# A change to a kernel

A Trainium2 kernel in Tile. Each change is traced through the code before it is run; then its result is given, and at the end why.

## The kernel

This version passes the check below. Lines that stand in the diff are not repeated here, as marked.

~~~python
from collections import deque
from contextlib import ExitStack
import concourse.bass as bass
import concourse.tile as tile
from concourse import mybir
# ... lines 6 to 11 stand in the diff
PSUM = bass.MemoryType.PSUM
P = 128
LN_EPS = 1e-5
EPS = 1e-6
NH = 16
# ... lines 17 to 22 stand in the diff
    ctx: ExitStack,
    tc: tile.TileContext,
    x: bass.AP,
    W_attn: bass.AP,
    b_attn: bass.AP,
    W_proj: bass.AP,
    b_proj: bass.AP,
    score_gain: bass.AP,
    gate_w: bass.AP,
    gate_b: bass.AP,
    w1: bass.AP,
    b1: bass.AP,
    w2: bass.AP,
    b2: bass.AP,
    wg: bass.AP,
    bg: bass.AP,
    w3: bass.AP,
    b3: bass.AP,
    out: bass.AP,
):
    nc = tc.nc
    B, T, C = x.shape
    E, _, F = w1.shape
    NT = B * T
    TB = T // P
    NTB = NT // P
# ... lines 49 to 59 stand in the diff
    ident = const.tile([P, P], F32, name="ident")
    make_identity(nc, ident)
    causal = const.tile([P, CH], F32, name="causal")
    nc.gpsimd.memset(causal, 1.0)
    nc.gpsimd.affine_select(
        out=causal, in_=causal, compare_op=ALU.is_ge, fill=0.0,
        base=0, pattern=[[1, CH]], channel_multiplier=-1,
    )
    hmask = const.tile([P, NH], F32, name="hmask")
    nc.gpsimd.memset(hmask, 1.0)
    for base, step in ((0, -D), (D - 1, D)):
        nc.gpsimd.affine_select(
            out=hmask, in_=hmask, compare_op=ALU.is_ge, fill=0.0,
            base=base, pattern=[[step, NH]], channel_multiplier=1 if step < 0 else -1,
        )
    rmask = const.tile([P, NR], F32, name="rmask")
    nc.vector.tensor_reduce(rmask, hmask.rearrange("p (g r) -> p r g", r=NR), AX.X, ALU.add)
    first = const.tile([P, E], F32, name="first")
    for e in range(E):
# ... lines 79 to 89 stand in the diff
    nc.scalar.dma_start(bp, b_proj.partition_broadcast(P))
    gain = const.tile([P, 1], F32, name="gain")
    nc.scalar.dma_start(gain, score_gain.partition_broadcast(P))
    gb = const.tile([P, E], F32, name="gb")
    nc.scalar.dma_start(gb, gate_b.partition_broadcast(P))
    Wp = const.tile([P, C], F32, name="Wp")
    nc.scalar.dma_start(Wp, W_proj)
    gw = const.tile([P, E], F32, name="gw")
# ... lines 98 to 142 stand in the diff
            for i in range(TB):
                nc.vector.bn_stats(st[:, i, :], xt[:, t0 + i, :])
                nc.vector.bn_aggr(mv[:, i, :], st[:, i, :])
            rstd = ln.tile([P, TB], F32, tag="rstd", name=f"rstd_{b}")
# ... lines 147 to 181 stand in the diff
            nc.vector.tensor_reduce(kmean, ksum, AX.X, ALU.add)
            nc.vector.tensor_scalar_mul(kmean, kmean, 1.0 / T)
            nc.vector.tensor_scalar(kT, kT, kmean, None, ALU.subtract)
            rotate(kR, kT)
            km[b], kmR[b] = [], []
            for to, src, tag in ((km[b], kT, "n"), (kmR[b], kR, "r")):
                for r in range(NR):
                    m = kpool.tile([P, T], F32, tag="km", name=f"km{tag}_{b}_{r}")
                    nc.scalar.activation(m, src, AF.Copy, scale=rmask[:, r : r + 1])
                    to.append(m)
            V[b] = vpool.tile([P, TB, VW], F32, tag="V", name=f"V_{b}")
            nc.gpsimd.memset(V[b], 1.0)
# ... lines 194 to 202 stand in the diff
                    nc.vector.tensor_tensor(
                        V[b][:, c * CB + i, : NH * (D + 1)].rearrange("p (h e) -> p h e", e=D + 1)[:, :, 0:D],
                        pv[:, i * P : (i + 1) * P].rearrange("p (h d) -> p h d", d=D),
                        bv.rearrange("p (h d) -> p h d", d=D),
                        ALU.add,
                    )
        chunks = [(b, c) for b in range(B) for c in range(NC)]
        def pass1():
            n_tiles = 0
            for b, c in chunks:
                a = small.tile([P, CB, NH], F32, tag="asum", name=f"asum_{b}_{c}")
                for i in range(CB):
                    q = slice((c * CB + i) * P, (c * CB + i + 1) * P)
                    for r in range(NR):
                        for g0 in range(2):
                            tiles = [pair(f"s1_{n_tiles + m}") for m in range(2)]
                            for m, g in enumerate((g0, g0 + 2)):
                                for k in range(NC):
                                    w = g if k == 0 else g ^ 1
                                    rows = slice(32 * w, 32 * w + 32)
                                    keys = km[b][r] if k == 0 else kmR[b][r]
                                    nc.tensor.matmul(
                                        tiles[m][:, k, :],
                                        (qT[b] if k == 0 else qR[b])[rows, q],
                                        keys[rows, k * CH : (k + 1) * CH],
                                        start=True, stop=True,
                                    )
                            for m, g in enumerate((g0, g0 + 2)):
                                h = g * NR + r
                                to = a[:, i, h : h + 1]
                                t = tiles[m].rearrange("p k n -> p (k n)")
                                if n_tiles % 3 == 2:
                                    nc.scalar.activation(t, t, AF.Abs, accum_out=to)
                                else:
                                    nc.vector.tensor_reduce(to, t, AX.X, ALU.add, apply_absolute_value=True)
                                n_tiles += 1
                        if (i, r) == (CB - 1, NR - 1):
                            scaled_queries(b, c, a)
                        yield
        scaled = set()
        qS = {}
        def scaled_queries(b, c, a):
            mad = small.tile([P, CB, NH], F32, tag="mad", name=f"mad_{b}_{c}")
            nc.vector.tensor_scalar(mad, a, 1.0 / T, EPS, ALU.mult, ALU.add)
            nc.vector.reciprocal(mad, mad)
            f = small.tile([P, CB, NH, D], F32, tag="f", name=f"f_{b}_{c}", bufs=1)
            nc.vector.tensor_scalar_mul(
                f.rearrange("p i h d -> p (i h) d"),
                mad.rearrange("p i h -> p (i h)").unsqueeze(2).to_broadcast([P, CB * NH, D]),
                gain,
            )
            pf = bank(f"pf_{b}_{c}")
            for i in range(CB):
                nc.tensor.transpose(
                    pf[:, i * P : (i + 1) * P], f[:, i, :, :].rearrange("p h d -> p (h d)"), ident
                )
            qS[b, c] = small.tile([P, CH], F32, tag="qS", name=f"qS_{b}_{c}")
            nc.vector.tensor_tensor(qS[b, c], pf, qT[b][:, c * CH : (c + 1) * CH], ALU.mult)
            scaled.add((b, c))
        later = deque()
        clock = [0]
        def after(steps, fn):
            later.append((clock[0] + steps, fn))
        def tick():
            clock[0] += 1
            for _ in range(len(later)):
                due, fn = later.popleft()
                if due <= clock[0]:
                    fn()
                else:
                    later.append((due, fn))
        def values(b, c, r, jg, us):
            acc = bank(f"av_{b}_{c}_{r}_{jg}")
            for dj in range(CB):
                off = dj * P if jg == c else 0
                for g in range(4):
                    h0 = (g * NR + r) * (D + 1)
                    nc.tensor.matmul(
                        acc[32 * g : 32 * g + 32, off:CH],
                        V[b][:, jg * CB + dj, h0 : h0 + 32],
                        us[dj][g // 2][:, g % 2, : CH - off],
                        start=(dj == 0), stop=(dj == CB - 1),
                    )
            if jg == 0:
                ys[b, c, r] = small.tile([P, CH], F32, tag="ys", name=f"ys_{b}_{c}_{r}")
                nc.scalar.copy(ys[b, c, r], acc)
            else:
                nc.vector.tensor_tensor(ys[b, c, r], acc, ys[b, c, r], ALU.add)
            if jg == c:
                after(1, lambda: normalize(b, c, r))
        def normalize(b, c, r):
            pt = bank(f"py_{b}_{c}_{r}").rearrange("p (i g e) -> p i g e", i=CB, g=4)
            y = ys.pop((b, c, r))
            for i in range(CB):
                nc.tensor.transpose(
                    pt[:, i, :, :].rearrange("p g e -> p (g e)"), y[:, i * P : (i + 1) * P], ident
                )
            rs = small.tile([P, CB, 4], F32, tag="rs", name=f"rs_{b}_{c}_{r}")
            nc.vector.tensor_scalar_add(rs, pt[:, :, :, D], EPS)
            nc.vector.reciprocal(rs, rs)
            if r == 0:
                yt[b, c] = small.tile([P, CB, C], F32, tag="yt", name=f"yt_{b}_{c}")
            nc.vector.tensor_tensor(
                yt[b, c].rearrange("p i (g q d) -> p i g q d", g=4, q=NR)[:, :, :, r, :],
                pt[:, :, :, 0:D],
                rs.unsqueeze(3).to_broadcast([P, CB, 4, D]),
                ALU.mult,
            )
# ... lines 311 to 328 stand in the diff
            for b, c in chunks:
                for r in range(NR):
                    for jg in range(c + 1):
                        us = []
                        for dj in range(CB):
                            j = jg * CB + dj
                            off = dj * P if jg == c else 0
                            w = CH - off
                            yield (b, c), w
                            us.append([])
                            tiles = [pair(f"s2_{n_tiles + m}") for m in range(2)]
                            for g in range(4):
                                rows = slice(32 * g, 32 * g + 32)
                                nc.tensor.matmul(
                                    tiles[g // 2][:, g % 2, off:CH],
                                    km[b][r][rows, j * P : (j + 1) * P],
                                    qS[b, c][rows, off:CH],
                                    start=True, stop=True,
                                )
                            for m in range(2):
                                t = tiles[m][:, :, off:CH]
                                u = upool.tile([P, 2, CH], F32, tag="u", name=f"u_{n_tiles}")
                                uw = u[:, :, :w]
                                if jg == c:
                                    nc.vector.scalar_tensor_tensor(
                                        uw, t, 0.0, causal[:, :w].unsqueeze(1).to_broadcast([P, 2, w]),
                                        ALU.max, ALU.mult,
                                    )
                                else:
                                    nc.scalar.activation(uw, t, AF.Relu)
                                nc.scalar.activation(uw, uw, AF.Square)
                                if not tail[0]:
                                    nc.gpsimd.tensor_tensor(uw, uw, uw, ALU.mult)
                                elif n_tiles % 4:
                                    nc.vector.tensor_tensor(uw, uw, uw, ALU.mult)
                                else:
                                    nc.scalar.activation(uw, uw, AF.Square)
# ... lines 366 to 383 stand in the diff
                prepare(n // PER_B + 1)
            while w is not None and done + w <= (n - LAG) / N1 * W2 and unit in scaled:
# ... lines 386 to 513 stand in the diff
    "L0_ffn_wg", "L0_ffn_bg", "L0_ffn_w3", "L0_ffn_b3",
]
_OUTS = [((4, 1024, 128), "float32")]
def kernel(**inputs):
    import numpy as _np
    import concourse.bacc as _bacc
    import concourse.tile as _tile
    from concourse import mybir as _mybir
    from concourse.bass_utils import run_bass_kernel_spmd as _run
    nc = _bacc.Bacc("TRN2", target_bir_lowering=False, num_devices=1)
    arrays, args = {}, []
    for name in _INS:
        a = _np.ascontiguousarray(inputs[name])
        arrays[f"in_{name}_dram"] = a
        args.append(nc.dram_tensor(f"in_{name}_dram", a.shape, _mybir.dt.from_np(a.dtype), kind="ExternalInput").ap())
    for i, (shape, dtype) in enumerate(_OUTS):
        dt = _mybir.dt.from_np(_np.dtype(dtype))
        args.append(nc.dram_tensor(f"out_{i}_dram", shape, dt, kind="ExternalOutput").ap())
    with _tile.TileContext(nc) as tc:
        layer_kernel(tc, *args)
    r = _run(nc, [arrays], core_ids=[0])
    got = tuple(r.results[0][f"out_{i}_dram"] for i in range(len(_OUTS)))
    return got[0]
~~~

## The check

Each version is built for the chip and then run in the instruction-level simulator with its race detector on. The run must end, and the outputs must be finite and agree with the reference within bounds. A version can fail by a data race, a semaphore race, a deadlock, NaN or inf, wrong values, a read of memory that it has not written, or a refusal by the build. The simulator fills memory that was never written with NaN and refuses most reads of bytes that still belong to an earlier tile. Tile gives a tile its slot at its first write; tiles of one tag take their slots in the order in which the code first writes them, while other ready work may be reordered; a deadlock over slots is found when the kernel is built.

## Change 1, to the kernel above

~~~diff
--- before.py
+++ after.py
@@ -6,6 +6,8 @@
 from concourse.masks import make_identity
 from concourse._compat import with_exitstack
 F32 = mybir.dt.float32
+I32 = mybir.dt.int32
+U32 = mybir.dt.uint32
 AF = mybir.ActivationFunctionType
 ALU = mybir.AluOpType
 AX = mybir.AxisListType
@@ -17,6 +19,7 @@
 D = 8
 NR = 4
 CH = 512
+TS = 256
 VW = NH * (D + 1) + 24
 @with_exitstack
 def layer_kernel(
@@ -49,11 +52,12 @@
     NC = T // CH
     CB = CH // P
     FB = F // P
+    SB = TS // P
+    N_TILES = (2 * NT + E * (TS - 1)) // TS
     xf = x.flatten_outer_dims().rearrange("(n p) c -> p n c", p=P)
     of = out.flatten_outer_dims().rearrange("(n p) c -> p n c", p=P)
     const = ctx.enter_context(tc.tile_pool(name="const", bufs=1))
     xt = const.tile([P, NTB, C], F32, name="xt")
-    xnT = const.tile([P, NT], F32, name="xnT")
     half = TB // 2
     for i in range(2):
         nc.sync.dma_start(xt[:, i * half : (i + 1) * half, :], xf[:, i * half : (i + 1) * half, :])
@@ -79,11 +83,8 @@
         nc.gpsimd.memset(first[:, e : e + 1], float(E - e))
     Wa = const.tile([P, 3 * C], F32, name="Wa")
     nc.scalar.dma_start(Wa, W_attn)
-    NB = E * FB
-    rows = const.tile([3 * NB + 3, P], F32, name="rows")
-    for i, b in enumerate((b1, b2, bg)):
-        nc.scalar.dma_start(rows[i * NB : (i + 1) * NB, :], b.rearrange("e (f p) -> (e f) p", p=P))
-    nc.scalar.dma_start(rows[3 * NB : 3 * NB + 3, :], b_attn.rearrange("(j p) -> j p", p=P))
+    rows = const.tile([3, P], F32, name="rows")
+    nc.scalar.dma_start(rows, b_attn.rearrange("(j p) -> j p", p=P))
     bv = const.tile([P, C], F32, name="bv")
     nc.scalar.dma_start(bv, b_attn[2 * C : 3 * C].partition_broadcast(P))
     bp = const.tile([P, C], F32, name="bp")
@@ -98,45 +99,50 @@
     nc.scalar.dma_start(gw, gate_w)
     b3s = const.tile([E, C], F32, name="b3s")
     nc.scalar.dma_start(b3s, b3)
+    bes = const.tile([E, 3, F], F32, name="bes")
+    for i, b in enumerate((b1, b2, bg)):
+        nc.scalar.dma_start(bes[:, i, :], b)
     for b in range(1, B):
         nc.sync.dma_start(xt[:, b * TB : (b + 1) * TB, :], xf[:, b * TB : (b + 1) * TB, :])
-    experts = {}
-    wpool = ctx.enter_context(tc.tile_pool(name="wpool", bufs=2))
-    def load_expert(e):
-        w1s = wpool.tile([P, F], F32, tag="w1", name=f"w1_{e}")
-        nc.sync.dma_start(w1s, w1[e])
-        w2s = wpool.tile([P, F], F32, tag="w2", name=f"w2_{e}")
-        nc.sync.dma_start(w2s, w2[e])
-        wgs = wpool.tile([P, FB, F], F32, tag="wg", name=f"wg_{e}")
-        nc.sync.dma_start(wgs, wg[e].rearrange("(k p) g -> p k g", p=P))
-        w3s = wpool.tile([P, FB, C], F32, tag="w3", name=f"w3_{e}")
-        nc.sync.dma_start(w3s, w3[e].rearrange("(k p) h -> p k h", p=P))
-        experts[e] = (w1s, w2s, wgs, w3s)
-    biasT = const.tile([P, 3 * NB + 3], F32, name="biasT")
+    biasT = const.tile([P, 3], F32, name="biasT")
+    ahead = const.tile([P, P], F32, name="ahead")
+    nc.gpsimd.memset(ahead, 1.0)
+    nc.gpsimd.affine_select(
+        out=ahead, in_=ahead, compare_op=ALU.is_gt, fill=0.0,
+        base=0, pattern=[[1, P]], channel_multiplier=-1,
+    )
+    ones = const.tile([P, P], F32, name="ones")
+    nc.gpsimd.memset(ones, 1.0)
+    dram = ctx.enter_context(tc.tile_pool(name="dram", bufs=1, space=bass.MemoryType.DRAM))
+    WX = C + 1
+    xs = dram.tile([N_TILES * TS, WX], F32, name="xs")
+    yd = dram.tile([N_TILES * TS, C], F32, name="yd")
+    xnd = dram.tile([B, P, T], F32, name="xnd")
     with ExitStack() as att:
         pool = lambda name, bufs, **kw: att.enter_context(tc.tile_pool(name=name, bufs=bufs, **kw))
         ln = pool("ln", 1)
         nat = pool("nat", 2)
-        kpool = pool("kpool", 14)
+        kpool = pool("kpool", 12)
         vpool = pool("vpool", 2)
-        upool = pool("upool", 12)
         small = pool("small", 2)
+        gate = pool("gate", 1)
+        wpool = pool("wpool", 2)
+        fp = pool("fp", 2)
         ps = pool("ps", 4, space=PSUM)
         def pair(name):
             return ps.tile([P, 2, CH], F32, tag="pair", name=name)
         def bank(name):
             return pair(name)[:, 0, :]
         pb = bank("pb")
-        nb = 3 * NB + 3
-        nc.tensor.transpose(pb[:, :nb], rows, ident[:nb, :nb])
-        nc.vector.tensor_copy(biasT, pb[:, :nb])
-        bq = biasT[:, 3 * NB : 3 * NB + 1]
-        bk = biasT[:, 3 * NB + 1 : 3 * NB + 2]
+        nc.tensor.transpose(pb[:, :3], rows, ident[:3, :3])
+        nc.vector.tensor_copy(biasT, pb[:, :3])
+        bq, bk = biasT[:, 0:1], biasT[:, 1:2]
         qT, qR, km, kmR, V, yt, ys = {}, {}, {}, {}, {}, {}, {}
         def rotate(dst, src):
             for g in range(4):
                 nc.sync.dma_start(dst[32 * g : 32 * g + 32, :], src[32 * (g ^ 1) : 32 * (g ^ 1) + 32, :])
-        def prepare(b):
+        xnT = {}
+        def normed(b, xn):
             t0 = b * TB
             st = ln.tile([P, TB, 6], F32, tag="st", name=f"st_{b}")
             mv = ln.tile([P, TB, 2], F32, tag="mv", name=f"mv_{b}")
@@ -147,35 +153,41 @@
             nc.vector.tensor_scalar_add(rstd, mv[:, :, 1], LN_EPS)
             nc.scalar.activation(rstd, rstd, AF.Sqrt)
             nc.vector.reciprocal(rstd, rstd)
-            xn = ln.tile([P, TB, C], F32, tag="xn", name=f"xn_{b}")
             for i in range(TB):
                 nc.vector.tensor_scalar(
-                    xn[:, i, :], xt[:, t0 + i, :], mv[:, i, 0:1], rstd[:, i : i + 1],
+                    xn[:, i, 0:C], xt[:, t0 + i, :], mv[:, i, 0:1], rstd[:, i : i + 1],
                     ALU.subtract, ALU.mult,
                 )
             nc.gpsimd.tensor_tensor(
                 xt[:, t0 : t0 + TB, :], xt[:, t0 : t0 + TB, :],
                 bp.unsqueeze(1).to_broadcast([P, TB, C]), ALU.add,
             )
+            xnT[b] = ln.tile([P, T], F32, tag="xnT", name=f"xnT_{b}", bufs=2)
+            for c in range(NC):
+                pt = bank(f"pt_{b}_{c}")
+                for i in range(CB):
+                    nc.tensor.transpose(pt[:, i * P : (i + 1) * P], xn[:, c * CB + i, 0:C], ident)
+                nc.scalar.copy(xnT[b][:, c * CH : (c + 1) * CH], pt)
+            if b:
+                nc.sync.dma_start(xnd[b], xnT[b])
+        def prepare(b):
+            if b:
+                xnT[b] = ln.tile([P, T], F32, tag="xnT", name=f"xnTb_{b}", bufs=2)
+                nc.sync.dma_start(xnT[b], xnd[b])
             qT[b] = nat.tile([P, T], F32, tag="qT", name=f"qT_{b}")
             qR[b] = nat.tile([P, T], F32, tag="qR", name=f"qR_{b}")
             kT = ln.tile([P, T], F32, tag="kT", name=f"kT_{b}")
-            kR = ln.tile([P, TB, C], F32, tag="xn", name=f"kR_{b}").rearrange("p n c -> p (n c)")
+            kR = ln.tile([P, T], F32, tag="kR", name=f"kR_{b}")
             ksum = ln.tile([P, NC], F32, tag="ksum", name=f"ksum_{b}")
             for c in range(NC):
-                pt = bank(f"pxn_{b}_{c}")
-                for i in range(CB):
-                    nc.tensor.transpose(pt[:, i * P : (i + 1) * P], xn[:, c * CB + i, :], ident)
-                at = slice(b * T + c * CH, b * T + (c + 1) * CH)
                 here = slice(c * CH, (c + 1) * CH)
-                nc.scalar.copy(xnT[:, at], pt)
                 pk = bank(f"pk_{b}_{c}")
-                nc.tensor.matmul(pk, Wa[:, C : 2 * C], xnT[:, at], start=True, stop=True)
+                nc.tensor.matmul(pk, Wa[:, C : 2 * C], xnT[b][:, here], start=True, stop=True)
                 nc.scalar.activation(
                     kT[:, here], pk, AF.Identity, bias=bk, accum_out=ksum[:, c : c + 1]
                 )
                 pq = bank(f"pq_{b}_{c}")
-                nc.tensor.matmul(pq, Wa[:, 0:C], xnT[:, at], start=True, stop=True)
+                nc.tensor.matmul(pq, Wa[:, 0:C], xnT[b][:, here], start=True, stop=True)
                 nc.scalar.activation(qT[b][:, here], pq, AF.Identity, bias=bq)
             rotate(qR[b], qT[b])
             kmean = ln.tile([P, 1], F32, tag="kmean", name=f"kmean_{b}")
@@ -194,9 +206,9 @@
             for c in range(NC):
                 pv = bank(f"pv_{b}_{c}")
                 for i in range(CB):
-                    s0 = b * T + (c * CB + i) * P
+                    s0 = (c * CB + i) * P
                     nc.tensor.matmul(
-                        pv[:, i * P : (i + 1) * P], xnT[:, s0 : s0 + P], Wa[:, 2 * C : 3 * C],
+                        pv[:, i * P : (i + 1) * P], xnT[b][:, s0 : s0 + P], Wa[:, 2 * C : 3 * C],
                         start=True, stop=True,
                     )
                 for i in range(CB):
@@ -311,18 +323,23 @@
             if r == NR - 1:
                 after(1, lambda: transpose_y(b, c))
         def transpose_y(b, c):
-            pt = bank(f"pyT_{b}_{c}")
+            pt = pair(f"pyT_{b}_{c}")
             for i in range(CB):
-                nc.tensor.transpose(pt[:, i * P : (i + 1) * P], yt[b, c][:, i, :], ident)
+                nc.tensor.transpose(pt[:, 0, i * P : (i + 1) * P], yt[b, c][:, i, :], ident)
+                nc.tensor.transpose(pt[:E, 1, i * P : (i + 1) * P], we[:, (b * NC + c) * CB + i, :], ident)
             yT = small.tile([P, CH], F32, tag="yT", name=f"yT_{b}_{c}")
-            nc.scalar.copy(yT, pt)
-            after(1, lambda: project(b, c, yT))
-        def project(b, c, yT):
+            nc.scalar.copy(yT, pt[:, 0, :])
+            wT = small.tile([E, CH], F32, tag="wT", name=f"wT_{b}_{c}")
+            nc.vector.tensor_copy(wT, pt[:E, 1, :])
+            after(1, lambda: project(b, c, yT, wT))
+        def project(b, c, yT, wT):
             pp = bank(f"pp_{b}_{c}").rearrange("p (i k) -> p i k", i=CB)
             for i in range(CB):
-                nc.tensor.matmul(pp[:, i, :], yT[:, i * P : (i + 1) * P], Wp, start=True, stop=True)
+                nc.tensor.matmul(pp[:, i, :], yT[:, i * P : (i + 1) * P], Wp, start=True, stop=False)
+                nc.tensor.matmul(pp[:, i, :], wT[:, i * P : (i + 1) * P], b3s, start=False, stop=True)
             t0 = b * TB + c * CB
             nc.vector.tensor_tensor(xt[:, t0 : t0 + CB, :], pp, xt[:, t0 : t0 + CB, :], ALU.add)
+            added(b * NC + c)
         tail = [False]
         def pass2():
             n_tiles = 0
@@ -366,18 +383,238 @@
                                 us[-1].append(u)
                                 n_tiles += 1
                         after(2, lambda b=b, c=c, r=r, jg=jg, us=us: values(b, c, r, jg, us))
+        grid = [P, NTB, E]
+        over = lambda t: t.unsqueeze(2).to_broadcast(grid)
+        flat = lambda t: t.rearrange("p n e -> p (n e)")
+        we = gate.tile(grid, F32, name="we")
+        slot = [gate.tile([P, NTB], U32, name=f"slot_{k}") for k in range(2)]
+        owner = gate.tile([P, N_TILES], I32, name="owner")
+        biases = gate.tile([P, 3, FB, N_TILES], F32, name="biases")
+        def route(gp, xn):
+            plg = bank("plg")[:, : NTB * E].rearrange("p (n e) -> p n e", e=E)
+            for b in range(B):
+                for i in range(TB):
+                    nc.tensor.matmul(
+                        plg[:, b * TB + i, :], xnT[b][:, i * P : (i + 1) * P], gw, start=True, stop=True
+                    )
+                if b + 1 < B:
+                    normed(b + 1, xn[:, (b + 1) * TB : (b + 2) * TB, :])
+            lg = gp.tile(grid, F32, name="lg")
+            nc.vector.tensor_tensor(lg, plg, gb.unsqueeze(1).to_broadcast(grid), ALU.add)
+            top, hot = [], []
+            for k in range(2):
+                v = gp.tile([P, NTB], F32, name=f"v_{k}")
+                nc.vector.tensor_reduce(v, lg, AX.X, ALU.max)
+                o = gp.tile(grid, F32, name=f"hot_{k}")
+                nc.vector.tensor_tensor(o, lg, over(v), ALU.is_equal)
+                nc.vector.tensor_tensor(o, o, first.unsqueeze(1).to_broadcast(grid), ALU.mult)
+                m = gp.tile([P, NTB], F32, name=f"m_{k}")
+                nc.vector.tensor_reduce(m, o, AX.X, ALU.max)
+                nc.vector.tensor_tensor(o, o, over(m), ALU.is_equal)
+                if k == 0:
+                    nc.vector.scalar_tensor_tensor(flat(lg), flat(o), -3.0e38, flat(lg), ALU.mult, ALU.add)
+                top.append(v)
+                hot.append(o)
+            both = gp.tile(grid, F32, name="both")
+            nc.vector.tensor_tensor(both, hot[0], hot[1], ALU.add)
+            pn = pair("pn")
+            nc.tensor.matmul(pn[:, 0, : NTB * E], ahead, flat(both), start=True, stop=True)
+            nc.tensor.matmul(pn[:, 1, : NTB * E], ones, flat(both), start=True, stop=True)
+            ex = gp.tile([P, NTB], F32, name="ex")
+            nc.vector.tensor_tensor(ex, top[1], top[0], ALU.subtract)
+            nc.scalar.activation(ex, ex, AF.Exp)
+            pr = [gp.tile([P, NTB], F32, name=f"pr_{k}") for k in range(2)]
+            nc.vector.tensor_scalar_add(pr[0], ex, 1.0)
+            nc.vector.reciprocal(pr[0], pr[0])
+            nc.vector.tensor_tensor(pr[1], ex, pr[0], ALU.mult)
+            sums = [gp.tile([P, NTB + 1, E], F32, name=f"sums_{k}") for k in range(2)]
+            nc.vector.memset(sums[0][:, 0:1, :], 0.0)
+            nc.vector.tensor_copy(flat(sums[0][:, 1:, :]), pn[:, 1, : NTB * E])
+            step = 1
+            while step <= NTB:
+                a, o = sums
+                nc.vector.tensor_copy(o[:, :step, :], a[:, :step, :])
+                nc.vector.tensor_tensor(o[:, step:, :], a[:, step:, :], a[:, : NTB + 1 - step, :], ALU.add)
+                sums.reverse()
+                step *= 2
+            before = sums[0]
+            full = NT // TS
+            over_k = gp.tile([P, E, full], F32, name="over_k")
+            nc.vector.tensor_tensor(
+                over_k, before[:, NTB, :].unsqueeze(2).to_broadcast([P, E, full]),
+                steps[:, :full].unsqueeze(1).to_broadcast([P, E, full]), ALU.is_gt,
+            )
+            ends = [gp.tile([P, E], F32, name=f"ends_{k}") for k in range(2)]
+            own = gp.tile([P, E], F32, name="own")
+            nc.vector.tensor_reduce(own, over_k, AX.X, ALU.add)
+            nc.vector.tensor_copy(ends[0], own)
+            step = 1
+            while step < E:
+                a, o = ends
+                nc.vector.tensor_copy(o[:, :step], a[:, :step])
+                nc.vector.tensor_tensor(o[:, step:], a[:, step:], a[:, : E - step], ALU.add)
+                ends.reverse()
+                step *= 2
+            end = ends[0]
+            start = ends[1]
+            nc.vector.tensor_tensor(start, end, own, ALU.subtract)
+            nc.vector.tensor_scalar_mul(start, start, float(TS))
+            at = gp.tile(grid, F32, name="at")
+            nc.vector.tensor_tensor(flat(at), pn[:, 0, : NTB * E], flat(before[:, :NTB, :]), ALU.add)
+            nc.vector.tensor_tensor(at, at, start.unsqueeze(1).to_broadcast(grid), ALU.add)
+            for k in range(2):
+                o = gp.tile(grid, F32, name=f"at_{k}")
+                nc.vector.tensor_tensor(o, at, hot[k], ALU.mult)
+                f = gp.tile([P, NTB], F32, name=f"slotf_{k}")
+                nc.vector.tensor_reduce(f, o, AX.X, ALU.add)
+                nc.vector.tensor_copy(slot[k], f)
+            past = gp.tile([P, N_TILES, E], F32, name="past")
+            nc.vector.tensor_tensor(
+                past, tiles_f.unsqueeze(2).to_broadcast([P, N_TILES, E]),
+                end.unsqueeze(1).to_broadcast([P, N_TILES, E]), ALU.is_ge,
+            )
+            of_tile = gp.tile([P, N_TILES], F32, name="of_tile")
+            nc.vector.tensor_reduce(of_tile, past, AX.X, ALU.add)
+            nc.vector.tensor_scalar_min(of_tile, of_tile, float(E - 1))
+            nc.vector.tensor_copy(owner, of_tile)
+            one = gp.tile([E, N_TILES], F32, name="one")
+            nc.vector.tensor_scalar(one, of_tile[:E, :], expert_f[:E, :], None, ALU.is_equal)
+            pbs = bank("pbs")[:, : 3 * FB * N_TILES].rearrange("p (i f n) -> p i f n", i=3, f=FB)
+            for i in range(3):
+                for f in range(FB):
+                    nc.tensor.matmul(pbs[:, i, f, :], bes[:, i, f * P : (f + 1) * P], one, start=True, stop=True)
+            nc.vector.tensor_copy(
+                biases.rearrange("p i f n -> p (i f n)"), pbs.rearrange("p i f n -> p (i f n)")
+            )
+            for k in range(2):
+                nc.vector.tensor_copy(xn[:, :, C], pr[k])
+                for n in range(NTB):
+                    nc.gpsimd.indirect_dma_start(
+                        out=xs, out_offset=bass.IndirectOffsetOnAxis(ap=slot[k][:, n : n + 1], axis=0),
+                        in_=xn[:, n, :], in_offset=None,
+                    )
+            nc.vector.tensor_tensor(hot[0], hot[0], over(pr[0]), ALU.mult)
+            nc.vector.tensor_tensor(hot[1], hot[1], over(pr[1]), ALU.mult)
+            nc.vector.tensor_tensor(we, hot[0], hot[1], ALU.add)
+        loaded, zs, ss = {}, {}, {}
+        def load(i):
+            e = nc.sync.value_load(owner[0:1, i : i + 1], min_val=0, max_val=E - 1)
+            this = bass.DynSlice(e, 1)
+            xg = fp.tile([P, SB, WX], F32, tag="xg", name=f"xg_{i}")
+            nc.sync.dma_start(xg, xs[i * TS : (i + 1) * TS, :].rearrange("(n p) c -> p n c", p=P))
+            w1s = wpool.tile([P, F], F32, tag="w1", name=f"w1_{i}")
+            nc.sync.dma_start(w1s, w1[this, :, :].rearrange("e p f -> p (e f)"))
+            w2s = wpool.tile([P, F], F32, tag="w2", name=f"w2_{i}")
+            nc.sync.dma_start(w2s, w2[this, :, :].rearrange("e p f -> p (e f)"))
+            wgs = wpool.tile([P, FB, F], F32, tag="wg", name=f"wg_{i}")
+            nc.sync.dma_start(wgs, wg[this, :, :].rearrange("e (k p) g -> p (e k) g", p=P))
+            w3s = wpool.tile([P, FB, C], F32, tag="w3", name=f"w3_{i}")
+            nc.sync.dma_start(w3s, w3[this, :, :].rearrange("e (k p) h -> p (e k) h", p=P))
+            loaded[i] = (xg, w1s, w2s, wgs, w3s)
+        def up(i):
+            xg, w1s, w2s, _, _ = loaded[i]
+            pt = bank(f"px_{i}")
+            for n in range(SB):
+                nc.tensor.transpose(pt[:, n * P : (n + 1) * P], xg[:, n, 0:C], ident)
+            xT = fp.tile([P, TS], F32, tag="xT", name=f"xT_{i}")
+            nc.scalar.copy(xT, pt[:, :TS])
+            hs = pair(f"h_{i}").rearrange("p k (f n) -> p k f n", f=FB)
+            for f in range(FB):
+                for k, w in enumerate((w1s, w2s)):
+                    nc.tensor.matmul(hs[:, k, f, :], w[:, f * P : (f + 1) * P], xT, start=True, stop=True)
+            z = fp.tile([P, FB, TS], F32, tag="z", name=f"z_{i}")
+            for f in range(FB):
+                nc.scalar.activation(z[:, f, :], hs[:, 0, f, :], AF.Identity, bias=biases[:, 0, f, i : i + 1])
+                nc.vector.scalar_tensor_tensor(
+                    z[:, f, :], hs[:, 1, f, :], biases[:, 1, f, i : i + 1], z[:, f, :], ALU.add, ALU.mult
+                )
+            zs[i] = z
+        def mix(i):
+            wgs = loaded[i][3]
+            z = zs.pop(i)
+            s = fp.tile([P, FB, TS], F32, tag="s", name=f"s_{i}")
+            pg = bank(f"g_{i}").rearrange("p (g n) -> p g n", g=FB)
+            for g in range(FB):
+                for f in range(FB):
+                    nc.tensor.matmul(
+                        pg[:, g, :], wgs[:, f, g * P : (g + 1) * P], z[:, f, :],
+                        start=(f == 0), stop=(f == FB - 1),
+                    )
+                nc.scalar.activation(s[:, g, :], pg[:, g, :], AF.Silu, bias=biases[:, 2, g, i : i + 1])
+            ss[i] = s
+        def down(i):
+            xg, _, _, _, w3s = loaded.pop(i)
+            s = ss.pop(i)
+            py = bank(f"y_{i}").rearrange("p (n c) -> p n c", c=C)[:, :SB, :]
+            for n in range(SB):
+                for g in range(FB):
+                    nc.tensor.matmul(
+                        py[:, n, :], s[:, g, n * P : (n + 1) * P], w3s[:, g, :],
+                        start=(g == 0), stop=(g == FB - 1),
+                    )
+            y = fp.tile([P, SB, C], F32, tag="y", name=f"ye_{i}")
+            nc.vector.tensor_tensor(y, py, xg[:, :, C:WX].to_broadcast([P, SB, C]), ALU.mult)
+            nc.sync.dma_start(yd[i * TS : (i + 1) * TS, :].rearrange("(n p) c -> p n c", p=P), y)
+        def expert_steps():
+            for i in range(N_TILES + 3):
+                if i < N_TILES:
+                    load(i)
+                if 1 <= i <= N_TILES:
+                    up(i - 1)
+                if 2 <= i <= N_TILES + 1:
+                    mix(i - 2)
+                if i >= 3:
+                    down(i - 3)
+                yield
+        times = {}
+        def added(t):
+            times[t] = times.get(t, 0) + 1
+            if times[t] == 2:
+                nc.sync.dma_start(of[:, t * CB : (t + 1) * CB, :], xt[:, t * CB : (t + 1) * CB, :])
+        def collect(t):
+            for k in range(2):
+                got = fp.tile([P, CB, C], F32, tag="got", name=f"got_{t}_{k}")
+                for i in range(CB):
+                    n = t * CB + i
+                    nc.gpsimd.indirect_dma_start(
+                        out=got[:, i, :], out_offset=None, in_=yd,
+                        in_offset=bass.IndirectOffsetOnAxis(ap=slot[k][:, n : n + 1], axis=0),
+                    )
+                nc.vector.tensor_tensor(xt[:, t * CB : (t + 1) * CB, :], got, xt[:, t * CB : (t + 1) * CB, :], ALU.add)
+            added(t)
         N1 = len(chunks) * CB * NR
         PER_B = N1 // B
         W2 = B * NR * sum(
             CH - (dj * P if jg == c else 0) for c in range(NC) for jg in range(c + 1) for dj in range(CB)
         )
         LAG = PER_B * 5 // 8
-        prepare(0)
-        for e in range(2):
-            load_expert(e)
-        one, two = pass1(), pass2()
+        FIRST, LAST = PER_B // 4, N1 - PER_B * 3 // 8
+        with ExitStack() as routing:
+            gp = routing.enter_context(tc.tile_pool(name="route", bufs=1, side="right"))
+            xn = gp.tile([P, NTB, WX], F32, name="xn")
+            zero = gp.tile([P, N_TILES * TS * WX // P // 6], F32, name="zero")
+            nc.gpsimd.memset(zero, 0.0)
+            zn = N_TILES * TS * WX // P // 6
+            for i in range(6):
+                nc.sync.dma_start(
+                    xs.rearrange("(p n) c -> p (n c)", p=P)[:, i * zn : (i + 1) * zn], zero
+                )
+            steps = gp.tile([P, NT // TS], F32, name="steps")
+            tiles_f = gp.tile([P, N_TILES], F32, name="tiles_f")
+            expert_f = gp.tile([P, 1], F32, name="expert_f")
+            for t, pattern, cm in (
+                (steps, [[TS, NT // TS]], 0), (tiles_f, [[1, N_TILES]], 0), (expert_f, [[0, 1]], 1)
+            ):
+                nc.gpsimd.iota(
+                    t, pattern=pattern, base=0, channel_multiplier=cm, allow_small_or_imprecise_dtypes=True
+                )
+            normed(0, xn[:, :TB, :])
+            prepare(0)
+            route(gp, xn)
+        upool = att.enter_context(tc.tile_pool(name="upool", bufs=9, side="right"))
+        one, two, three = pass1(), pass2(), expert_steps()
         unit, w = next(two)
-        done = 0
+        done = tiles_done = chunks_done = 0
         for n in range(N1):
             next(one)
             if n % PER_B == LAG + 4 and n // PER_B + 1 < B:
@@ -386,128 +623,21 @@
                 done += w
                 unit, w = next(two, (None, None))
                 tick()
+            while tiles_done < N_TILES + 3 and tiles_done <= (n - FIRST) / (LAST - FIRST) * (N_TILES + 3):
+                next(three)
+                tiles_done += 1
+            if tiles_done == N_TILES + 3 and chunks_done < NT // CH and n % 4 == 3:
+                collect(chunks_done)
+                chunks_done += 1
         tail[0] = True
         while w is not None:
             unit, w = next(two, (None, None))
             tick()
+            if chunks_done < NT // CH:
+                collect(chunks_done)
+                chunks_done += 1
         while later:
             tick()
-    with ExitStack() as ffn:
-        pool = lambda name, bufs, **kw: ffn.enter_context(tc.tile_pool(name=name, bufs=bufs, **kw))
-        gp = pool("gp", 1)
-        hp = pool("hp", 3)
-        ps_h = pool("ps_h", 6, space=PSUM)
-        ps_y = pool("ps_y", 2, space=PSUM)
-        plg = ps_y.tile([P, CB, P], F32, tag="y", name="plg")
-        plg = plg.rearrange("p i k -> p (i k)")[:, : NTB * E].rearrange("p (n e) -> p n e", e=E)
-        for n in range(NTB):
-            nc.tensor.matmul(plg[:, n, :], xnT[:, n * P : (n + 1) * P], gw, start=True, stop=True)
-        grid = [P, NTB, E]
-        over = lambda t: t.unsqueeze(2).to_broadcast(grid)
-        flat = lambda t: t.rearrange("p n e -> p (n e)")
-        lg = gp.tile(grid, F32, name="lg")
-        nc.vector.tensor_tensor(lg, plg, gb.unsqueeze(1).to_broadcast(grid), ALU.add)
-        top, hot = [], []
-        for r in range(2):
-            v = gp.tile([P, NTB], F32, name=f"v_{r}")
-            nc.vector.tensor_reduce(v, lg, AX.X, ALU.max)
-            o = gp.tile(grid, F32, name=f"hot_{r}")
-            nc.vector.tensor_tensor(o, lg, over(v), ALU.is_equal)
-            nc.vector.tensor_tensor(o, o, first.unsqueeze(1).to_broadcast(grid), ALU.mult)
-            m = gp.tile([P, NTB], F32, name=f"m_{r}")
-            nc.vector.tensor_reduce(m, o, AX.X, ALU.max)
-            nc.vector.tensor_tensor(o, o, over(m), ALU.is_equal)
-            if r == 0:
-                nc.vector.scalar_tensor_tensor(flat(lg), flat(o), -3.0e38, flat(lg), ALU.mult, ALU.add)
-            top.append(v)
-            hot.append(o)
-        ex = gp.tile([P, NTB], F32, name="ex")
-        nc.vector.tensor_tensor(ex, top[1], top[0], ALU.subtract)
-        nc.scalar.activation(ex, ex, AF.Exp)
-        p1 = gp.tile([P, NTB], F32, name="p1")
-        nc.vector.tensor_scalar_add(p1, ex, 1.0)
-        nc.vector.reciprocal(p1, p1)
-        nc.vector.tensor_tensor(ex, ex, p1, ALU.mult)
-        we = gp.tile(grid, F32, name="we")
-        nc.vector.tensor_tensor(hot[0], hot[0], over(p1), ALU.mult)
-        nc.vector.tensor_tensor(hot[1], hot[1], over(ex), ALU.mult)
-        nc.vector.tensor_tensor(we, hot[0], hot[1], ALU.add)
-        zs, ss, accs = {}, {}, {}
-        def bank(name):
-            return ps_h.tile([P, CH], F32, tag="h", name=name)
-        def begin(t):
-            pw = bank(f"pw_{t}")
-            for i in range(CB):
-                nc.tensor.transpose(pw[:E, i * P : (i + 1) * P], we[:, t * CB + i, :], ident)
-            wT = hp.tile([E, CH], F32, tag="wT", name=f"wT_{t}")
-            nc.vector.tensor_copy(wT, pw[:E, :])
-            pb3 = ps_y.tile([P, CB, C], F32, tag="y", name=f"pb3_{t}")
-            for i in range(CB):
-                nc.tensor.matmul(pb3[:, i, :], wT[:, i * P : (i + 1) * P], b3s, start=True, stop=True)
-            accs[t] = xt[:, t * CB : (t + 1) * CB, :]
-            nc.vector.tensor_tensor(accs[t], pb3, accs[t], ALU.add)
-        def up(t, e):
-            w1s, w2s, _, _ = experts[e]
-            rhs = xnT[:, t * CH : (t + 1) * CH]
-            z = hp.tile([P, FB, CH], F32, tag="z", name=f"z_{t}_{e}")
-            for f in range(FB):
-                p1 = bank(f"h1_{t}_{e}_{f}")
-                nc.tensor.matmul(p1, w1s[:, f * P : (f + 1) * P], rhs, start=True, stop=True)
-                p2 = bank(f"h2_{t}_{e}_{f}")
-                nc.tensor.matmul(p2, w2s[:, f * P : (f + 1) * P], rhs, start=True, stop=True)
-                at = e * FB + f
-                nc.scalar.activation(z[:, f, :], p1, AF.Identity, bias=biasT[:, at : at + 1])
-                nc.vector.scalar_tensor_tensor(
-                    z[:, f, :], p2, biasT[:, NB + at : NB + at + 1], z[:, f, :], ALU.add, ALU.mult
-                )
-            zs[t, e] = z
-        def mix(t, e):
-            _, _, wgs, _ = experts[e]
-            z = zs.pop((t, e))
-            s = hp.tile([P, FB, CH], F32, tag="s", name=f"s_{t}_{e}")
-            for g in range(FB):
-                pg = bank(f"g_{t}_{e}_{g}")
-                for f in range(FB):
-                    nc.tensor.matmul(
-                        pg, wgs[:, f, g * P : (g + 1) * P], z[:, f, :], start=(f == 0), stop=(f == FB - 1)
-                    )
-                at = 2 * NB + e * FB + g
-                nc.scalar.activation(s[:, g, :], pg, AF.Silu, bias=biasT[:, at : at + 1])
-            ss[t, e] = s
-        def down(t, e):
-            _, _, _, w3s = experts[e]
-            s = ss.pop((t, e))
-            py = ps_y.tile([P, CB, C], F32, tag="y", name=f"y_{t}_{e}")
-            for i in range(CB):
-                for g in range(FB):
-                    nc.tensor.matmul(
-                        py[:, i, :], s[:, g, i * P : (i + 1) * P], w3s[:, g, :],
-                        start=(g == 0), stop=(g == FB - 1),
-                    )
-            acc = accs[t]
-            for i in range(CB):
-                nc.vector.scalar_tensor_tensor(
-                    acc[:, i, :], py[:, i, :], we[:, t * CB + i, e : e + 1], acc[:, i, :], ALU.mult, ALU.add
-                )
-            if e == E - 1:
-                nc.sync.dma_start(of[:, t * CB : (t + 1) * CB, :], acc)
-        items = [(t, e) for e in range(E) for t in range(NT // CH)]
-        for n in range(len(items) + 2):
-            if n < len(items):
-                up(*items[n])
-            if 1 <= n <= len(items):
-                mix(*items[n - 1])
-            if n >= 2:
-                t, e = items[n - 2]
-                if t == NT // CH - 1 and e + 2 < E:
-                    load_next = e + 2
-                else:
-                    load_next = None
-                if e == 0:
-                    begin(t)
-                down(t, e)
-                if load_next is not None:
-                    load_expert(load_next)
 _INS = [
     "L0_attn_x", "L0_attn_W_attn", "L0_attn_b_attn", "L0_attn_W_proj", "L0_attn_b_proj", "L0_attn_score_gain",
     "L0_ffn_gate_w", "L0_ffn_gate_b", "L0_ffn_w1", "L0_ffn_b1", "L0_ffn_w2", "L0_ffn_b2",
~~~

### Trace

1. The hunks, in order.
   - New names are I32, U32, `TS = 256`, SB and N_TILES. The full-size `xnT` leaves const.
   - `rows` and `biasT` shrink, and `bes`, `ahead`, `ones` and the DRAM tiles `xs`, `yd`, `xnd` are added.
   - `kpool` goes 14 to 12, and `gate`, `wpool` (2) and `fp` (2) join the attention pools. `upool` moves to the right side with 9.
   - `normed` is split out of `prepare`. `xnT` becomes an `ln` tag with 2 slots.
   - `transpose_y` and `project` add the gate transpose and the b3 product.
   - `route`, `load`, `up`, `mix`, `down`, `expert_steps`, `added` and `collect` are new. The main loop interleaves them and the old FFN goes.

2. Sizes. The output is (4, 1024, 128), so NT=4096, NTB=32 and TB=8. `hs[:, k, f, :]` must match `xT` of 256 columns out of 512, so FB=2 and F=256. E is not printed; E=8 is taken for sizing. N_TILES = (8192+2040)//256 = 39. The zero fill needs 39·256·129/128 = 10062 columns, six pieces of 1677, exact. Every slot row is below 39·256. `plg` and each half of `pn` use 256 columns, and `pbs` uses 3·2·39 = 234, all within one bank's 512.

3. Space in bytes per partition, each tile padded to 32.
   - const: xt 16384, ident 512, causal 2048, hmask 64, rmask 32, first 32, Wa 1536, rows 512, bv 512, bp 512, gain 32, gb 32, Wp 512, gw 32, b3s 512, bes 3072, biasT 32, ahead 512, ones 512; sum 27392.
   - ln: 192+64+32+8192+4096+4096+32+32 = 16736.
   - nat 16384, kpool 49152, vpool 2·5376 = 10752.
   - small: 2·10816+2048 = 23680.
   - gate 2400, wpool 10240, fp 2·9248 = 18496. The left side totals 175232.
   - upool 9·4096 = 36864, giving 212096. The Trainium skill, "SBUF — State Buffer", puts about 208 KiB as usable, so about 700 bytes remain. The route pool sums to about 36.2 KB, below upool's 36864, and closes before upool opens.

4. `xnT` with two slots. `xnT_2` is written in `normed(2)`, after the uses of `xnT_0` in `prepare(0)` and the b=0 logits. `prepare(1)` writes `xnTb_1` from `xnd[1]`, which `if b: nc.sync.dma_start(xnd[b], xnT[b])` wrote in `normed(1)`. The reload has its writer under that name.

5. Do 12 km slots starve? b=0 takes 8 and `kmn_1` takes 4. `kmr_1` then needs four releases. `kmr_0_r` is read only by pass1 of b=0, up to n=28+r, and those pairs do not depend on `kmr_1`. At n=56 `kmn_2` can take b=0's n tiles, whose last pass2 matmuls come near n=52. No cycle with slots handed out from a free set. A strict ring would also have caught the old 14, since `kmr_1_2` would have needed `kmn_0_0`, so a free set is the consistent reading.

6. `project`: for each i, start=True with `yT`/`Wp`, then start=False with `wT`/`b3s` on the same 128 columns, before the next start. The Trainium skill, "PSUM — Partial Sum Buffer", says a first matmul clears bits over its bank and not the data. The finished columns of i−1 keep their sums. `wT` is [8, 512] at partition 0 and matches `b3s` [8, 128]. `we` is written in `route`, before pass2 reads it.

7. `route`: `xn[:, :, C]` receives `pr[0]`, 32 scatters read it, then `pr[1]` overwrites it. That write-after-read is between tracked tile accesses. `start = ends[1]` is overwritten from `end` and `own`; `own` is a separate tile and stays intact. `zero` is written by memset before the six stores, so padded rows of `xs` are finite. The GpSimd ops touch SBUF and DRAM only.

8. Expert pipeline, tile lives. In `expert_steps`, step i runs `load(i)`, `up(i - 1)`, `mix(i - 2)`, `down(i - 3)`.
   - Step 0: load 0.
   - Step 1: load 1, up 0.
   - Step 2: load 2, up 1, mix 0.
   - Step 3: load 3, up 2, mix 1, down 0.

   Tag `xg` is in `fp = pool("fp", 2)`. `xg_0` is written in load 0 and last read in down 0 by `nc.vector.tensor_tensor(y, py, xg[:, :, C:WX].to_broadcast(...), ALU.mult)`. `xg_1` likewise lives until down 1, at step 4. `xg_2` therefore has no slot until down 0 finishes.

9. Can down 0 finish before `xg_2` is loaded? Its `py` is `bank("y_0")`, a tile of tag "pair", as are all PSUM tiles here. Code order of first writes at step 3 is `px_2`, `h_2`, `g_1`, then `y_0`. The first write of `px_2` is `nc.tensor.transpose(pt[...], xg[:, n, 0:C], ident)` with xg = `xg_2`. Tiles of one tag are first written in code order, so `y_0` cannot be written before `px_2`. The chain closes:
   - `px_2` needs the `xg_2` DMA;
   - `xg_2` needs `xg_0` released;
   - that needs the `ye_0` multiply;
   - that needs `y_0`;
   - `y_0` must come after `px_2`.

   Free PSUM slots do not help, because the order is what binds.

10. Could another line release `xg_0` early? `loaded.pop(i)` is only Python bookkeeping; a release depends on every accessor, the multiply included. The gates are not copied out of `xg`. The main loop calls `next(three)` with the same step order whatever its pacing, so pass1 and pass2 pairs in between change nothing. The cycle does not depend on E, apart from needing at least three tiles, which 8192 assignments guarantee.

11. The other loaded tags. `w1` and `w2` are last read in `up`: `w1_2` waits on up 0, long past. `wg_2` waits on mix 0 at step 2, and up 1, ahead of it, needs only `xg_1`, `w1_1` and `w2_1` of the loaded tiles, so it closes. `w3_2` waits on down 0, but its reader is down 2; alone it would only delay that load. `z` and `s` have at most two live. `got` is only used after all expert steps.

12. Weighing. Arithmetic, has_written handling, reloads and space close, space by about 700 bytes. The cycle between the two `xg` slots and the order of the pair tag appears on every schedule that keeps first writes of a tag in code order, and it is met while the kernel is built, before any value exists. The remaining doubt is whether `y_0` might be let past `px_2`, and whether an unseen API limit stops the build earlier. The forecast is a deadlock over slots.

Verdict before the run: it deadlocks (chance of passing: 23 in 100).

### Result

The version deadlocked.

~~~text
DeadlockException: Deadlock detected!
Tile V_2_3776 (needed by I-3777, InstMemset from kernel.py::205) is waiting for a slot of tag 'V' of pool 'vpool' (bufs=2); all of that tag's slots are held by V_0_262, V_1_1505.
Tile xnTb_3_5950 (needed by I-5951, InstDMACopy from kernel.py::176) is waiting for a slot of tag 'xnT' of pool 'ln' (bufs=2); all of that tag's slots are held by xnTb_1_1458, xnTb_2_3729.
Tile xg_2_1046 (needed by I-1047, InstDMACopy from kernel.py::504) is waiting for a slot of tag 'xg' of pool 'fp' (bufs=2); all of that tag's slots are held by xg_0_897, xg_1_964.
Tile w3_2_1054 (needed by I-1055, InstDMACopy from kernel.py::512) is waiting for a slot of tag 'w3' of pool 'wpool' (bufs=2); all of that tag's slots are held by w3_0_905, w3_1_972.
If the tiles on a line above must be live at the same time, raise bufs= for their tag or give some of them another tag.
  line 662, in kernel: with _tile.TileContext(nc) as tc:
~~~

## Trying a fix

Steps 8 to 10 found it: I-1047, the write of `xg_2_1046`, waits while `xg_0_897` and `xg_1_964` hold both `xg` slots. The waiting `w3_2_1054` needs the same `down(0)`. `y_0` must therefore be first written before `px_2`.

~~~diff
--- before.py
+++ after.py
@@ -558,4 +558,6 @@
         def expert_steps():
             for i in range(N_TILES + 3):
+                if i >= 3:
+                    down(i - 3)
                 if i < N_TILES:
                     load(i)
@@ -564,6 +566,4 @@
                 if 2 <= i <= N_TILES + 1:
                     mix(i - 2)
-                if i >= 3:
-                    down(i - 3)
                 yield
         times = {}
~~~

At step 3 `y_0` now comes before `px_2`. It needs only `s_0` and `w3_0`, so `xg_0` is released, `xg_2` loads and `px_2` follows; each later step repeats this. No tile or byte is added, which matters with about 700 bytes left by the trace's count. The `z` and `s` lives still fit two slots. The remaining risk is a fault that the build stop hid, in the indirect DMAs, the runtime weight slices or the `km` slots. Chance of passing: 77 in 100.

The patched version passed the check.

The run confirms that running `down(i - 3)` first cures the cycle; on a chip the patched version was not run. "`y_0` must therefore be first written before `px_2`" is too strong: a third `xg` slot would also open this cycle, though its 1056 bytes exceed the about 700 left. "It needs only `s_0` and `w3_0`" omits the `pair` slot that `y_0` takes; the release of `xg_0` also waits for the multiply into `ye_0`. Compared with a third slot, the patch gives up loading `xg_2` before `down(0)` ends.

## Why change 1 failed

The deciding rule is the one stated with the check: tiles of one tag are first written in the order of the code. Besides, a slot stays taken until its tile's last access. The kernel before the change had no such cycle: `up` read the resident `xnT`, and `load_expert` for a later expert came after the `down` that last read the slot's old weights.

On a chip. The build stops while the instructions are being ordered, so no program exists and nothing reaches a chip.

The trace in hindsight. Steps 8 and 9 decided it, and step 11's point that `w3_2` waits on down 0 holds too. Step 3's left-side sum of 175232 and total of 212096 recount correctly; its "about 36.2 KB" for the route pool recounts to 36096 bytes, still below 36864. The result settles the doubt in step 12: `y_0` is not let past `px_2`. The patched version's pass shows that no second fault that the check can see stood behind the cycle. Step 5's free set rested on an inference about slot choice, and step 2's E=8 was assumed; neither affects the cycle. The waits on tags `V` and `xnT` were not foreseen; they are likely followers, as later pair tiles stand behind `px_2`.

To carry over. When a software pipeline reloads tiles per step, compare each load tag's bufs with the steps from load to last reader, and check whether that reader's output shares a tag with an earlier-written tile that needs the new load.
